# Vector-engine ordering in the edge-grouping stage: one-hot (`ohs`) buffer reuse between `spread` and `slot`

A Trainium2 kernel in raw Bass, reviewed for correctness before it was run.

## The reference

~~~python
import numpy as np
import jax
import jax.numpy as jnp
def _softmax(x, axis=-1):
    return jax.nn.softmax(x, axis=axis)
def _gelu(x):
    return jax.nn.gelu(x, approximate=True)
def _silu(x):
    return jax.nn.silu(x)
def _sigmoid(x):
    return jax.nn.sigmoid(x)
def _layernorm(x, axis=-1, eps=1e-05):
    m = jnp.mean(x, axis=axis, keepdims=True)
    v = jnp.var(x, axis=axis, keepdims=True)
    return (x - m) / jnp.sqrt(v + eps)
def _scatter_add(tgt, idx, src, axis=0):
    return tgt.at[idx].add(src)
def _segment_sum(src, seg, n):
    return jax.ops.segment_sum(src, seg, n)
kernel_name = 'mk_gps_d1_gnn_r16_ed1417'
def setup_inputs(seed: int=0):
    np.random.seed(seed)
    _w = jnp.asarray
    def _rec_inputs():
        import jax
        import jax.numpy as jnp
        _gk = jax.random.key(seed)
        x = -0.0003713 + 1 * jax.random.normal(jax.random.fold_in(_gk, 1), (3125, 256), jnp.float32)
        _s = jax.random.randint(jax.random.fold_in(_gk, 2), (25000,), 0, 3125, jnp.int32)
        _d = jax.random.randint(jax.random.fold_in(_gk, 3), (25000,), 0, 3125, jnp.int32)
        _loop = jnp.arange(3125, dtype=jnp.int32)
        src = jnp.concatenate([_s, _d, _loop])
        dst = jnp.concatenate([_d, _s, _loop])
        _o = jnp.argsort(dst, stable=True)
        src = src[_o]
        dst = dst[_o]
        edge_weight = jax.random.uniform(jax.random.fold_in(_gk, 12), (53125,), jnp.float32, 0.0, 0.999999)
        return (x, src, dst, edge_weight)
    x, src, dst, edge_weight = _rec_inputs()
    def _L0_gnn_setup():
        import jax, jax.numpy as jnp
        import numpy as np
        N = 3125
        E = 50000
        D = 256
        HD = 128
        LAYERS = 2
        HEADS = 4
        def _spmm(row, col, val, x):
            return jax.ops.segment_sum(val[:, None] * x[col], row, num_segments=N)
        key = jax.random.key(seed)
        ks = jax.random.split(key, 6)
        inputs_emb = jax.random.normal(ks[0], (N, D), dtype=jnp.float32)
        edge_row = jax.random.randint(ks[1], (E,), 0, N, dtype=jnp.int32)
        edge_col = jax.random.randint(ks[2], (E,), 0, N, dtype=jnp.int32)
        edge_val = jax.random.uniform(ks[3], (E,), dtype=jnp.float32)
        W0 = jax.random.normal(ks[4], (HD, D), dtype=jnp.float32) * (1.0 / np.sqrt(D))
        b0 = jnp.zeros((HD,), dtype=jnp.float32)
        W1 = jax.random.normal(ks[5], (HD, HD), dtype=jnp.float32) * (1.0 / np.sqrt(HD))
        b1 = jnp.zeros((HD,), dtype=jnp.float32)
        return {'inputs_emb': inputs_emb, 'W0': W0, 'b0': b0, 'W1': W1, 'b1': b1, 'edge_val': edge_val, 'edge_row': edge_row, 'edge_col': edge_col}
    _L0_gnn_all = _L0_gnn_setup()
    _L0_gnn_in = {k: v for k, v in _L0_gnn_all.items() if k in ('W0', 'b0', 'W1', 'b1')}
    del _L0_gnn_all
    def _L0_mix_setup():
        import jax, jax.numpy as jnp
        import numpy as np
        import math
        EMBED = 256
        HEADS = 4
        HEAD_DIM = EMBED // HEADS
        OUT_DIM = 256
        LN_EPS = 1e-05
        def _qkv_init(key):
            spread = math.sqrt(3.0 / EMBED)
            gain, delta = (0.01, 0.01)
            w = jax.random.uniform(key, (EMBED, EMBED), minval=-spread, maxval=spread) * gain
            return w + delta * jnp.eye(EMBED, dtype=w.dtype)
        def _layer_norm(x, g, b):
            mu = jnp.mean(x, axis=-1, keepdims=True)
            var = jnp.mean(jnp.square(x - mu), axis=-1, keepdims=True)
            return (x - mu) * jax.lax.rsqrt(var + LN_EPS) * g + b
        def _split_heads(x, B, S):
            return x.reshape(B, S, HEADS, HEAD_DIM).transpose(0, 2, 1, 3)
        key = jax.random.key(seed)
        ks = jax.random.split(key, 6)
        seq = jax.random.normal(ks[0], (4, 512, EMBED), dtype=jnp.float32)
        wq = _qkv_init(ks[1])
        wk = _qkv_init(ks[2])
        wv = _qkv_init(ks[3])
        bound = 1.0 / math.sqrt(EMBED)
        wo = jax.random.uniform(ks[4], (OUT_DIM, EMBED), minval=-bound, maxval=bound)
        bo = jax.random.uniform(ks[5], (OUT_DIM,), minval=-bound, maxval=bound)
        ln_k_g = jnp.ones((HEAD_DIM,), jnp.float32)
        ln_k_b = jnp.zeros((HEAD_DIM,), jnp.float32)
        ln_v_g = jnp.ones((HEAD_DIM,), jnp.float32)
        ln_v_b = jnp.zeros((HEAD_DIM,), jnp.float32)
        return {'seq': seq, 'wq': wq, 'wk': wk, 'wv': wv, 'wo': wo, 'bo': bo, 'ln_k_g': ln_k_g, 'ln_k_b': ln_k_b, 'ln_v_g': ln_v_g, 'ln_v_b': ln_v_b}
    _L0_mix_all = _L0_mix_setup()
    _L0_mix_in = {k: v for k, v in _L0_mix_all.items() if k in ('wq', 'wk', 'wv', 'wo', 'bo', 'ln_k_g', 'ln_k_b', 'ln_v_g', 'ln_v_b')}
    del _L0_mix_all
    def _L0_ffn_setup():
        import math
        import jax, jax.numpy as jnp
        import numpy as np
        CAPACITY_FACTOR = 1.25
        key = jax.random.key(seed)
        ks = jax.random.split(key, 5)
        B, L, D, F, E = (8, 512, 256, 1024, 8)
        h = jax.random.normal(ks[0], (B, L, D), dtype=jnp.float32)
        gate_w = jax.random.normal(ks[1], (D, E), dtype=jnp.float32) * 0.02
        gate_b = jnp.zeros((E,), dtype=jnp.float32)
        w1 = jax.random.normal(ks[2], (E, D, F), dtype=jnp.float32) * (1.0 / math.sqrt(D))
        b1 = jnp.zeros((E, F), dtype=jnp.float32)
        w2 = jax.random.normal(ks[3], (E, F, D), dtype=jnp.float32) * (1.0 / math.sqrt(F))
        b2 = jnp.zeros((E, D), dtype=jnp.float32)
        return {'h': h, 'gate_w': gate_w, 'gate_b': gate_b, 'w1': w1, 'b1': b1, 'w2': w2, 'b2': b2}
    _L0_ffn_all = _L0_ffn_setup()
    _L0_ffn_in = {k: v for k, v in _L0_ffn_all.items() if k in ('gate_w', 'gate_b', 'w1', 'b1', 'w2', 'b2')}
    del _L0_ffn_all
    return {'x': x, 'src': src, 'dst': dst, 'edge_weight': edge_weight, 'L0_gnn_W0': _L0_gnn_in['W0'], 'L0_gnn_b0': _L0_gnn_in['b0'], 'L0_gnn_W1': _L0_gnn_in['W1'], 'L0_gnn_b1': _L0_gnn_in['b1'], 'L0_mix_wq': _L0_mix_in['wq'], 'L0_mix_wk': _L0_mix_in['wk'], 'L0_mix_wv': _L0_mix_in['wv'], 'L0_mix_wo': _L0_mix_in['wo'], 'L0_mix_bo': _L0_mix_in['bo'], 'L0_mix_ln_k_g': _L0_mix_in['ln_k_g'], 'L0_mix_ln_k_b': _L0_mix_in['ln_k_b'], 'L0_mix_ln_v_g': _L0_mix_in['ln_v_g'], 'L0_mix_ln_v_b': _L0_mix_in['ln_v_b'], 'L0_ffn_gate_w': _L0_ffn_in['gate_w'], 'L0_ffn_gate_b': _L0_ffn_in['gate_b'], 'L0_ffn_w1': _L0_ffn_in['w1'], 'L0_ffn_b1': _L0_ffn_in['b1'], 'L0_ffn_w2': _L0_ffn_in['w2'], 'L0_ffn_b2': _L0_ffn_in['b2']}
def reference(x, src, dst, edge_weight, L0_gnn_W0, L0_gnn_b0, L0_gnn_W1, L0_gnn_b1, L0_mix_wq, L0_mix_wk, L0_mix_wv, L0_mix_wo, L0_mix_bo, L0_mix_ln_k_g, L0_mix_ln_k_b, L0_mix_ln_v_g, L0_mix_ln_v_b, L0_ffn_gate_w, L0_ffn_gate_b, L0_ffn_w1, L0_ffn_b1, L0_ffn_w2, L0_ffn_b2):
    import jax
    import jax.numpy as jnp
    def _L0_gnn_ref(inputs_emb, W0, b0, W1, b1, edge_val, edge_row, edge_col):
        import jax, jax.numpy as jnp
        import numpy as np
        N = 3125
        E = 50000
        D = 256
        HD = 128
        LAYERS = 2
        HEADS = 4
        def _spmm(row, col, val, x):
            return jax.ops.segment_sum(val[:, None] * x[col], row, num_segments=N)
        weights = [(W0, b0), (W1, b1)]
        h = _spmm(edge_row, edge_col, edge_val, inputs_emb)
        head_outs = []
        for _ in range(HEADS):
            outputs = h
            layer_outs = []
            for l, (W, b) in enumerate(weights):
                z = _spmm(edge_row, edge_col, edge_val, outputs)
                AxW = jax.nn.softmax(z @ W.T + b, axis=1)
                outputs = AxW if l == 0 else jnp.concatenate([AxW, AxW], axis=1)
                layer_outs.append(AxW)
            head_outs.append(jnp.concatenate(layer_outs, axis=1) + h)
        final = jnp.mean(jnp.stack(head_outs), axis=0)
        return jnp.tanh(final)
    def _L0_mix_ref(seq, wq, wk, wv, wo, bo, ln_k_g, ln_k_b, ln_v_g, ln_v_b):
        import jax, jax.numpy as jnp
        import numpy as np
        import math
        EMBED = 256
        HEADS = 4
        HEAD_DIM = EMBED // HEADS
        OUT_DIM = 256
        LN_EPS = 1e-05
        def _qkv_init(key):
            spread = math.sqrt(3.0 / EMBED)
            gain, delta = (0.01, 0.01)
            w = jax.random.uniform(key, (EMBED, EMBED), minval=-spread, maxval=spread) * gain
            return w + delta * jnp.eye(EMBED, dtype=w.dtype)
        def _layer_norm(x, g, b):
            mu = jnp.mean(x, axis=-1, keepdims=True)
            var = jnp.mean(jnp.square(x - mu), axis=-1, keepdims=True)
            return (x - mu) * jax.lax.rsqrt(var + LN_EPS) * g + b
        def _split_heads(x, B, S):
            return x.reshape(B, S, HEADS, HEAD_DIM).transpose(0, 2, 1, 3)
        B, S, _ = seq.shape
        q = _split_heads(seq @ wq.T, B, S)
        k = _split_heads(seq @ wk.T, B, S)
        v = _split_heads(seq @ wv.T, B, S)
        k = _layer_norm(k, ln_k_g, ln_k_b)
        v = _layer_norm(v, ln_v_g, ln_v_b)
        kv = jnp.einsum('bhsd,bhse->bhde', k, v) / S
        ga = jnp.einsum('bhsd,bhde->bhse', q, kv)
        ga = ga.transpose(0, 2, 1, 3).reshape(B, S, EMBED)
        return ga @ wo.T + bo
    def _L0_ffn_ref(h, gate_w, gate_b, w1, b1, w2, b2):
        import math
        import jax, jax.numpy as jnp
        import numpy as np
        CAPACITY_FACTOR = 1.25
        B, L, D = h.shape
        E = gate_w.shape[1]
        T = B * L
        C = max(1, math.ceil(CAPACITY_FACTOR * T / E))
        x = h.reshape(T, D)
        logits = x @ gate_w + gate_b
        probs = jax.nn.softmax(logits, axis=-1)
        idx = jnp.argmax(probs, axis=-1)
        prb = jnp.take_along_axis(probs, idx[:, None], axis=1)[:, 0]
        one_hot = jax.nn.one_hot(idx, E, dtype=jnp.float32)
        pos = (jnp.cumsum(one_hot, axis=0) * one_hot).sum(-1).astype(jnp.int32) - 1
        kept = pos < C
        pos_safe = jnp.where(kept, pos, C)
        buf = jnp.zeros((E, C, D), dtype=h.dtype).at[idx, pos_safe].set(x, mode='drop')
        hmid = jax.nn.relu(jnp.einsum('ecd,edf->ecf', buf, w1) + b1[:, None, :])
        ybuf = jnp.einsum('ecf,efd->ecd', hmid, w2) + b2[:, None, :]
        pos_g = jnp.minimum(pos, C - 1)
        y_tok = ybuf[idx, pos_g] * (prb * kept)[:, None]
        y = y_tok.reshape(B, L, D)
        y = jnp.nan_to_num(y, nan=0.0, posinf=10000.0, neginf=-10000.0)
        return y
    xn = _layernorm(x, axis=-1)
    x = x + _L0_gnn_ref(xn, L0_gnn_W0, L0_gnn_b0, L0_gnn_W1, L0_gnn_b1, edge_weight, src, dst) + _L0_mix_ref(xn[None], L0_mix_wq, L0_mix_wk, L0_mix_wv, L0_mix_wo, L0_mix_bo, L0_mix_ln_k_g, L0_mix_ln_k_b, L0_mix_ln_v_g, L0_mix_ln_v_b)[0]
    x = x + _L0_ffn_ref(_layernorm(x, axis=-1)[None], L0_ffn_gate_w, L0_ffn_gate_b, L0_ffn_w1, L0_ffn_b1, L0_ffn_w2, L0_ffn_b2)[0]
    return x
_drawn_inputs = setup_inputs
def setup_inputs(seed=0):
    import zlib
    import numpy as np
    out = dict(_drawn_inputs(seed))
    spreads = {'L0_gnn_b0': (0.0, 2.0),
     'L0_gnn_b1': (0.0, 2.0),
     'L0_mix_ln_k_g': (1.0, 0.6),
     'L0_mix_ln_k_b': (0.0, 0.8),
     'L0_mix_ln_v_g': (1.0, 0.6),
     'L0_mix_ln_v_b': (0.0, 0.8),
     'L0_ffn_gate_b': (0.0, 0.1),
     'L0_ffn_b1': (0.0, 0.8),
     'L0_ffn_b2': (0.0, 0.606)}
    factors = {'L0_gnn_W0': 15.929,
     'L0_gnn_W1': 64.0,
     'L0_mix_wq': 8.0,
     'L0_mix_wk': 8.0,
     'L0_mix_wv': 7.797,
     'L0_mix_wo': 7.79,
     'L0_mix_bo': 3.949}
    for name, (base, spread) in spreads.items():
        noise = np.random.default_rng([zlib.crc32(name.encode()), seed]).standard_normal(out[name].shape)
        drawn = base * np.exp(spread * noise) if base else spread * noise
        out[name] = jnp.asarray(drawn.astype(out[name].dtype))
    for name, factor in factors.items():
        out[name] = (out[name] * factor).astype(out[name].dtype)
    return out
~~~

## The kernel before

This version failed with a data race:

~~~text
RaceCondition: Single-core race (core 0)
WRITE(work) without proper synchronization with prior op READ(work) which is DVE instruction #109, but this WRITE is only synchronized with DVE instructions through #103.
Prior Instruction I-2981 : DVE TensorTensor out=[dt.bfloat16@V_set+1800:[[4500, 128], [1, 450]]] in=[dt.bfloat16@work_set+1412:[[2560, 128], [2, 9], [18, 25], [1, 2]], dt.bfloat16@P01_set+8550:[[12800, 128], [2, 9], [0, 25], [1, 2]]] op=AluOpType.mult  update:S[s_pay]++1
Current Instruction I-2982 : DVE TensorTensor out=[dt.bfloat16@work_set+1412:[[2560, 128], [1, 450]]] in=[dt.bfloat16@P01_set+9450:[[12800, 128], [1, 450]], dt.bfloat16@P01_set+6336:[[12800, 128], [0, 25], [1, 18]]] op=AluOpType.is_equal  update:S[s_dve]++1
~~~

Parts that the change does not touch are left out, as marked.

~~~python
from contextlib import ExitStack, contextmanager
import concourse.bass as bass
from concourse import mybir
from concourse.alu_op_type import AluOpType as ALU
F32 = mybir.dt.float32
BF16 = mybir.dt.bfloat16
F16 = mybir.dt.float16
I32 = mybir.dt.int32
ACT = mybir.ActivationFunctionType
AX_X = mybir.AxisListType.X
ds = bass.ds
N = 3125
E = 53125
D = 256
H = 128
P = 128
NT = 25
NE = 8
CAPX = 489
XS = 512
F = 1024
NH = 8
HD = 64
FMAX = 3.4028234663852886e38
LAST = N - (NT - 1) * P
NP = NT * P
NR = 25
NG = NT * NR
EP = 125
ET = E // EP
WC = 18
WIN = P * WC
SW = NR * WC
GT = 5
MAGIC = float(1.5 * 2 ** 23)
CHUNK = 391
EPS = 1e-5
NWL = 18
NTR = 23
KV_AT = [2] * 8 + [1] * 9 + [0] * 8
KV_DONE = 19
NORMED_AT = [0] * 19 + [4, 4, 4, 4, 4, 5]
PARTS = ((0, 8, 0, 2), (8, 16, 2, 4), (16, NR, 4, 7))
DW = 3
SLOTS = 5
def ge(eng, semaphore, value):
    if not isinstance(value, int) or value > 0:
        eng.wait_ge(semaphore, value)
def graph_program(nc, a, out):
    ctx = ExitStack()
    with ctx:
        def sb(name, shape, dt=F32):
            return ctx.enter_context(nc.sbuf_tensor(name, shape, dt))
        def sem(name):
            return ctx.enter_context(nc.semaphore(name))
        def dram(name, shape, dt=F32):
            return nc.dram_tensor(name, shape, dt, kind="Internal").ap()
# ... lines 58 to 61 left out
        XN = sb("XN", [P, NT, D])
        HT = sb("HT", [P, 2, NP])
        ADJ = sb("ADJ", [P, SLOTS, NP])
        P01 = sb("P01", [P, NT, D])
        Y = sb("Y", [P, NT, H])
        work = sb("work", [P, SLOTS, D])
        V = sb("V", [P, 2, 5 * SW], BF16)
# ... lines 69 to 133 left out
        KC = adjf[:, 0:NT * 512].rearrange("p (t n) -> p t n", t=NT)
# ... lines 135 to 141 left out
        M = sb("M", [P, 2, D])
# ... lines 143 to 156 left out
        LT = p01[0:NE, 0:NP]
        LG = yf[:, 0:NT * NE].rearrange("p (t e) -> p t e", e=NE)
# ... lines 159 to 173 left out
        G = P01
# ... lines 175 to 186 left out
        ps = ctx.enter_context(nc.psum_tensor("ps", [P, 8, 512], F32))
# ... lines 188 to 200 left out
        s_rankrd = sem("s_rankrd")
        s_pay = sem("s_pay")
        s_slotted = sem("s_slotted")
        s_recrd = sem("s_recrd")
# ... lines 205 to 289 left out
        def _(sp):
# ... lines 291 to 329 left out
            for half_n in range(2):
                for j in range(NT):
                    ge(sp, s_tile, half_n * NT + j - SLOTS + 1)
                    sp.dma_start(ADJ[:, j % SLOTS, 0:4 * CHUNK], adj_dram[j, :, half_n * 4 * CHUNK:(half_n + 1) * 4 * CHUNK]).then_inc(s_ald[j % SLOTS], 16)
            for l in (0, 1):
# ... lines 335 to 408 left out
        def _(act):
            act.wait_ge(s_wt, NTR)
            for to, bank in ((wkvT[:, 0, :], ps[:, 4, :]), (wkvT[:, 1, :], ps[:, 5, :]),
                             (woT, ps[:, 6, :].rearrange("p (r n) -> p r n", r=2)), (W0T[:, :, :], ps[:, 7, 0:2 * P].rearrange("p (r n) -> p r n", r=2)),
                             (W1T[:, :], ps[:, 7, 2 * P:3 * P]), (b1T[:, :, :], ps[:, 7, 3 * P:3 * P + 64].rearrange("p (f e) -> p f e", e=NE))):
                nc.scalar.copy(to, bank).then_inc(s_wtc, 1)
            act.wait_ge(s_var, 1)
            nc.scalar.activation(lnr[:, :], lnb[:, :], ACT.Sqrt).then_inc(s_root, 1)
            act.wait_ge(s_constv, 1)
            def kv(m):
                act.wait_ge(phase["mixa", "turned"], m + 1)
                nc.scalar.copy(work[:, 0, :], ps[:, 4, 0:D]).then_inc(phase["mixa", "xt"], 1)
                act.wait_ge(phase["mixa", "prod"], m + 1)
                nc.scalar.copy(KC[:, m, :], ps[:, 5, :])
                ge(act, s_sq, m)
                for h in range(NH):
                    head = nc.scalar.activation(sq[:, 0, h * HD:(h + 1) * HD], ps[:, 5, h * HD:(h + 1) * HD], ACT.Square,
                                                accum_out=hvar[:, m * NH + h:m * NH + h + 1])
                head.then_inc(s_sq, 1)
            m = 0
            for j in range(NT):
                for _ in range(KV_AT[j]):
                    kv(m)
                    m += 1
                if j == KV_DONE:
                    act.wait_ge(s_hvar, 1)
                    nc.scalar.activation(hrs[:, :], hvar[:, :], ACT.Sqrt).then_inc(s_hroot, 1)
                act.wait_ge(s_slotted, j + 1)
                nc.scalar.copy(recs[:, :, j * NR:(j + 1) * NR], ps[:, 2 + j % 2, 0:5 * NR].rearrange("p (f s) -> p f s", f=5)).then_inc(s_recrd, 1)
            def weigh(j, k, c):
                g0, g1 = PARTS[c][0:2]
                act.wait_ge(s_hot, (j * len(PARTS) + c) * 2 + 1)
                for g in range(g0 + DW, g1):
                    nc.scalar.activation(bc[k][:, g, :], bc[k][:, g, :], ACT.Copy, scale=recs[:, 2, j * NR + g:j * NR + g + 1]).then_inc(s_wgt, 1)
            def evac(j, slot, c):
                if c == 0:
                    ge(act, s_ast[slot], 16 * (j // 2))
                for q in range(*PARTS[c][2:4]):
                    w = min(4, NR - 4 * q)
                    act.wait_ge(s_bmm, j * NR + 4 * q + w)
                    dst = ADJ[:, slot, :].rearrange("p (r g) -> p r g", g=NR)[:, :, 4 * q:4 * q + w]
                    nc.scalar.copy(dst, ps[:, q, 0:w * P].rearrange("p (g r) -> p r g", r=P)).then_inc(s_bev, 1)
            for c in range(len(PARTS)):
                weigh(0, 0, c)
            for j in range(NT):
                for c in range(len(PARTS)):
                    if j < NT - 1:
                        weigh(j + 1, 1 - j % 2, c)
                    evac(j, j % 2, c)
                    if c == 1:
                        act.wait_ge(phase["mixb", "turned"], j + 1)
                        nc.scalar.copy(work[:, 0, :], ps[:, 7, 0:D]).then_inc(phase["mixb", "xt"], 1)
            for half in range(2):
                act.wait_ge(s_tile, (half + 1) * NT)
                for dd in range(2):
                    for q in range(4):
                        c = (half * 4 + q) * CHUNK
                        nc.scalar.copy(HT[:, dd, c:c + CHUNK], ps[:, dd * 4 + q, 0:CHUNK]).then_inc(s_acc, 1)
            for l in (0, 1):
                if l == 1:
                    for j in range(NT):
                        act.wait_ge(s_sum[0], j + 1)
                        nc.scalar.activation(work[:, j % SLOTS, 0:H], work[:, j % SLOTS, 0:H], ACT.Tanh).then_inc(s_tanh[0], 1)
                act.wait_ge(s_zt[l], NT)
                for q in range(8):
                    c = q * CHUNK
                    if l == 0:
                        nc.scalar.activation(HT[:, 0, c:c + CHUNK], ps[:, q, 0:CHUNK], ACT.Identity, bias=cols[:, 0:1]).then_inc(s_z[l], 1)
                    else:
                        nc.scalar.copy(HT[:, 0, c:c + CHUNK], ps[:, q, 0:CHUNK]).then_inc(s_z[l], 1)
                def ex(j):
                    s = j % SLOTS
                    act.wait_ge(s_nm[l], j + 1)
                    ge(act, s_sm[0] if l == 0 else s_sum[1], j - SLOTS + 1)
                    nc.scalar.activation(work[:, s, 0:H], ps[:, s % 3, 0:H], ACT.Exp, bias=nmx[:, s:s + 1],
                                         accum_out=rsum[:, s:s + 1]).then_inc(s_ex[l], 1)
                ex(0)
                for j in range(NT):
                    if j + 1 < NT:
                        ex(j + 1)
                    if l == 1:
                        act.wait_ge(s_sum[1], j + 1)
                        nc.scalar.activation(P01[:, j, H:2 * H], P01[:, j, H:2 * H], ACT.Tanh).then_inc(s_tanh[1], 1)
            act.wait_ge(s_var, 2)
            nc.scalar.activation(lnr[:, :], lnb[:, :], ACT.Sqrt).then_inc(s_root, 1)
            def logits(c):
                w = min(NP - c * 512, 512)
                act.wait_ge(phase["gate", "prod"], c + 1)
                nc.scalar.copy(LT[:, c * 512:c * 512 + w], ps[0:NE, c % 2, 0:w]).then_inc(phase["gate", "read"], 1)
            for j in range(NT):
                act.wait_ge(phase["gate", "turned"], j + 1)
                nc.scalar.copy(HT[:, :, j * P:(j + 1) * P], ps[:, 2 + j % SLOTS, 0:D].rearrange("p (c n) -> p c n", c=2)).then_inc(phase["gate", "xt"], 1)
                if j % 4 == 3 and j > 4:
                    logits(j // 4 - 1)
            logits(5)
            logits(6)
            act.wait_ge(s_exp8, 1)
            nc.scalar.activation(ta8, tb8, ACT.Exp).then_inc(s_exp8, 1)
            def rows_out(e, s):
                for c in range(2):
                    act.wait_ge(s_xbt, 2 * e + c + 1)
                    nc.scalar.copy(xbT[:, s, c, :], ps[:, c, :]).then_inc(s_xbv, 1)
            def hidden(e):
                for f in range(8):
                    act.wait_ge(s_hid, 8 * e + f + 1)
                    if f == 0:
                        ge(act, s_y, 4 * e)
                    nc.scalar.activation(hmT[:, f, 0:CAPX], ps[:, 2 + f % 3, 0:CAPX], ACT.Relu, bias=b1T[:, f, ds(e, 1)]).then_inc(s_hidv, 1)
            rows_out(0, 0)
            hidden(0)
            rows_out(1, 1)
            with act.Fori(1, NE // 2) as i:
                hidden(i * 2 - 1)
                rows_out(i * 2, 0)
                hidden(i * 2)
                rows_out(i * 2 + 1, 1)
            hidden(NE - 1)
        @block.vector
        def _(dve):
            v = nc.vector
            chain = [0]
            def link(ins):
                chain[0] += 1
                ins.then_inc(s_dve, 1)
                dve.wait_ge(s_dve, chain[0])
            def norm_scale(n):
                me, se, mo, so = bst[:, :, 1], bst[:, :, 2], bst[:, :, 4], bst[:, :, 5]
                link(v.tensor_tensor(lnm[:, :], me, mo, ALU.add))
                link(v.tensor_scalar(lnm[:, :], lnm[:, :], 0.5, None, ALU.mult))
                link(v.tensor_tensor(lna[:, :], me, mo, ALU.subtract))
                link(v.scalar_tensor_tensor(out=lna[:, :], in0=lna[:, :], scalar=0.25, in1=lna[:, :], op0=ALU.mult, op1=ALU.mult))
                link(v.tensor_tensor(lnb[:, :], se, so, ALU.add))
                link(v.scalar_tensor_tensor(out=lnb[:, :], in0=lnb[:, :], scalar=1.0 / D, in1=lna[:, :], op0=ALU.mult, op1=ALU.add))
                v.tensor_scalar(lnb[:, :], lnb[:, :], EPS, None, ALU.add).then_inc(s_var, 1)
                dve.wait_ge(s_root, n + 1)
                link(v.reciprocal(lna[:, :], lnr[:, :]))
                link(v.tensor_tensor(lna[:, :], lna[:, :], lnb[:, :], ALU.mult))
                link(v.tensor_tensor(lnr[:, :], lnr[:, :], lna[:, :], ALU.add))
                link(v.tensor_scalar(lnr[:, :], lnr[:, :], 0.5, None, ALU.mult))
                link(v.reciprocal(lnr[:, :], lnr[:, :]))
            dve.wait_ge(s_const, 1)
            link(v.tensor_copy(thr[:, :], ints[:, 0:NT]))
            dve.wait_ge(s_dst, 16)
            link(v.tensor_copy(samp, dflat.rearrange("p (k r) -> p k r", r=25)[:, :, 0]))
            link(v.tensor_tensor(cmp.rearrange("p (j k) -> p j k", k=17), samp.unsqueeze(1).to_broadcast([EP, NT, 17]),
                                 thr[0:EP, :].unsqueeze(2).to_broadcast([EP, NT, 17]), ALU.is_lt))
            v.tensor_reduce(cnt, cmp.rearrange("p (j k) -> p j k", k=17), AX_X, ALU.add).then_inc(s_cnt0, 1)
            dve.wait_ge(s_const, 9)
            v.tensor_copy(iota_n[:, :], ints[:, 32:32 + P])
            v.tensor_copy(iota_k[:, :], ints[:, 256:256 + 2 * P])
            v.tensor_copy(iota_s, ints[:, 512:512 + SW])
            v.tensor_scalar(fresh, ints[:, 1024:1024 + SW], 1.0, None, ALU.min)
            v.tensor_copy(before[:, :], before_f)
            v.tensor_copy(ident_b[:, :], ident[:, :])
            v.tensor_copy(ones_b[:, :], ones_f[:, :]).then_inc(s_constv, 1)
            dve.wait_ge(s_constv, 1)
            dve.wait_ge(s_tot0, 1)
            link(v.tensor_scalar(base_f, ps[0:1, 0, 0:NT], 25.0, -25.0, ALU.mult, ALU.add))
            v.tensor_scalar(base_i[:, :], base_f, 0.0, float(E - WIN), ALU.max, ALU.min).then_inc(s_base, 1)
            dve.wait_ge(s_x, 32)
            for j in range(NT):
                v.bn_stats(bst[:, j, :], X1[:, j, :]).then_inc(s_stats, 1)
            dve.wait_ge(s_wtc, 6)
            for c in range(2):
                link(v.tensor_reduce(hm[:, c, :], wkvT[:, c, :].rearrange("p (h d) -> p h d", d=HD), AX_X, ALU.add))
                link(v.tensor_scalar(hm[:, c, :], hm[:, c, :], 1.0 / HD, None, ALU.mult))
                w = wkvT[:, c, :].rearrange("p (h d) -> p h d", d=HD)
                link(v.tensor_tensor(w, w, hm[:, c, :].unsqueeze(2).to_broadcast([P, NH, HD]), ALU.subtract))
            v.memset(zpad[:, :], 0.0).then_inc(s_wtv, 1)
            dve.wait_ge(s_stats, NT)
            norm_scale(0)
            for j in range(NT):
                v.tensor_scalar(XN[:, j, :], X1[:, j, :], lnm[:, j:j + 1], lnr[:, j:j + 1], ALU.subtract, ALU.mult).then_inc(s_xn, 1)
            def prepare(g):
                c0, c1 = g * GT * WC, (g + 1) * GT * WC
                n = slice(c0, c1)
                dve.wait_ge(s_win[g], 16 * 3 * GT)
                v.tensor_copy(srcf[:, n], src_w[:, n])
                v.tensor_copy(pay[:, 2, n], val_w[:, n])
                link(v.tensor_copy(tmp[:, n], dst_w[:, n]))
                v.tensor_scalar(quo[:, n], srcf[:, n], 1.0 / NR, 0.5 / NR - 0.5, ALU.mult, ALU.add)
                v.tensor_tensor(val_w[:, n], val_w[:, n], pay[:, 2, n], ALU.subtract)
                link(v.tensor_tensor(row[:, n].rearrange("p (t c) -> p t c", c=WC), tmp[:, n].rearrange("p (t c) -> p t c", c=WC),
                                     thr[:, g * GT:(g + 1) * GT].unsqueeze(2).to_broadcast([P, GT, WC]), ALU.subtract))
                v.tensor_scalar(quo[:, n], quo[:, n], MAGIC, MAGIC, ALU.add, ALU.subtract)
                v.tensor_copy(pay[:, 3, n], val_w[:, n])
                link(v.scalar_tensor_tensor(out=tmp[:, n], in0=row[:, n], scalar=float(P - 1), in1=row[:, n], op0=ALU.subtract, op1=ALU.mult))
                v.scalar_tensor_tensor(out=srcf[:, n], in0=quo[:, n], scalar=-float(NR), in1=srcf[:, n], op0=ALU.mult, op1=ALU.add)
                v.tensor_tensor(pay[:, 4, n], val_w[:, n], pay[:, 3, n], ALU.subtract)
                link(v.tensor_scalar(tmp[:, n], tmp[:, n], 0.0, 64.0, ALU.is_gt, ALU.mult))
                v.tensor_copy(pay[:, 0, n], row[:, n])
                v.tensor_copy(pay[:, 1, n], quo[:, n])
                link(v.tensor_tensor(grp[:, n], tmp[:, n], srcf[:, n], ALU.add))
            def spread(j):
                oh = ohs[j % 2].rearrange("p (s c) -> p s c", c=WC)
                link(v.tensor_tensor(oh, iota_s.rearrange("p (s c) -> p s c", c=WC),
                                     grp[:, j * WC:(j + 1) * WC].unsqueeze(1).to_broadcast([P, NR, WC]), ALU.is_equal))
                ge(dve, s_rank, j - 1)
                v.tensor_tensor_scan(out=scan[j % 2], data0=fresh, data1=ohs[j % 2], initial=0.0, op0=ALU.mult, op1=ALU.add).then_inc(s_scan, 1)
            def slot(j):
                b = j % 2
                rk = rank[:, j * WC:(j + 1) * WC]
                dve.wait_ge(s_rank, j + 1)
                link(v.tensor_tensor(prod[b], ps[:, b, 0:SW], ohs[b], ALU.mult))
                with nc.allow_low_precision(reason="one term of each sum is not zero, and ranks are whole numbers"):
                    link(v.tensor_reduce(rk, prod[b].rearrange("p (s c) -> p c s", c=WC), AX_X, ALU.add))
                ge(dve, s_slotted, j - 1)
                v.tensor_tensor(ohk[b].rearrange("p (c k i) -> p c k i", k=P, i=2),
                                iota_k[:, :].rearrange("p (k i) -> p k i", i=2).unsqueeze(1).to_broadcast([P, WC // 2, P, 2]),
                                rk.rearrange("p (c i) -> p c i", i=2).unsqueeze(2).to_broadcast([P, WC // 2, P, 2]), ALU.is_equal)
                for f in range(5):
                    last = v.tensor_tensor(V[:, b, f * SW:(f + 1) * SW].rearrange("p (c s i) -> p c s i", s=NR, i=2),
                                           ohs[b].rearrange("p (s c i) -> p c s i", c=WC // 2, i=2),
                                           pay[:, f, j * WC:(j + 1) * WC].rearrange("p (c i) -> p c i", i=2).unsqueeze(2).to_broadcast([P, WC // 2, NR, 2]),
                                           ALU.mult)
                last.then_inc(s_pay, 1)
            def head_scale():
                dve.wait_ge(s_sq, NT)
                link(v.tensor_scalar(hvar[:, :], hvar[:, :], 1.0 / HD, EPS, ALU.mult, ALU.add))
                v.engine_nop().then_inc(s_hvar, 1)
                dve.wait_ge(s_hroot, 1)
                link(v.reciprocal(hta, hrs[:, :]))
                link(v.tensor_tensor(hta, hta, hvar[:, :], ALU.mult))
                link(v.tensor_tensor(hrs[:, :], hrs[:, :], hta, ALU.add))
                link(v.tensor_scalar(hrs[:, :], hrs[:, :], 0.5, None, ALU.mult))
                link(v.reciprocal(hrs[:, :], hrs[:, :]))
            def normed(m):
                ge(dve, s_kvt, m - 2)
                v.tensor_tensor(khat[:, m % 3, :].rearrange("p (h d) -> p h d", d=HD), KC[:, m, :].rearrange("p (h d) -> p h d", d=HD),
                                hrs[:, m * NH:(m + 1) * NH].unsqueeze(2).to_broadcast([P, NH, HD]), ALU.mult).then_inc(s_khat, 1)
            m = 0
            for j in range(NT):
                if j % GT == 0:
                    prepare(j // GT)
                spread(j)
                if j == KV_DONE:
                    head_scale()
                for _ in range(NORMED_AT[j]):
                    normed(m)
                    m += 1
                if j:
                    slot(j - 1)
            slot(NT - 1)
            link(v.tensor_scalar(grp, rank, 1.0, None, ALU.min))
            v.scalar_tensor_tensor(out=grp, in0=rank, scalar=float(P), in1=grp, op0=ALU.is_le, op1=ALU.mult, accum_out=found[:, :]).then_inc(s_found, 1)
            dve.wait_ge(s_found, 2)
            link(v.tensor_scalar(prow[:, :], ps[0:1, 0, 0:1], float(E), 1.0, ALU.is_lt, ALU.add))
            v.tensor_copy(rounds[:, :], prow[:, :]).then_inc(s_rounds, 1)
            dve.wait_ge(s_recrd, NT)
            link(v.tensor_tensor(recs[:, 2, :], recs[:, 2, :], recs[:, 3, :], ALU.add))
            link(v.tensor_tensor(recs[:, 2, :], recs[:, 2, :], recs[:, 4, :], ALU.add))
            dve.wait_ge(s_gv, 1)
            link(v.tensor_copy(gvb[:, :, :], ps[:, 7, 2 * P:2 * P + 2 * HD].rearrange("p (a e) -> p a e", e=HD)))
            dve.wait_ge(s_kvt, NT)
            for c in range(2):
                sv = ps[:, 6, c * P:(c + 1) * P].rearrange("p (h d) -> p h d", d=HD)
                g_v = gvb[:, 0, :].unsqueeze(1).to_broadcast([P, 2, HD])
                b_v = gvb[:, 1, :].unsqueeze(1).to_broadcast([P, 2, HD])
                t = work[:, 0, 0:P].rearrange("p (h d) -> p h d", d=HD)
                u = work[:, 1, 0:P].rearrange("p (h d) -> p h d", d=HD)
                k2 = kvp[:, c, :].rearrange("p (h d) -> p h d", d=HD)
                link(v.tensor_tensor(k2, ps[:, 4 + c, 0:P].rearrange("p (h d) -> p h d", d=HD), g_v, ALU.mult))
                link(v.tensor_copy(kvc[:, c, 0:1], ps[:, 7, c:c + 1]))
                link(v.tensor_scalar(t, b_v, kvc[:, c, 0:1], None, ALU.mult))
                link(v.tensor_tensor(k2, k2, t, ALU.add))
                link(v.tensor_scalar(k2, k2, cols[:, 1:2], None, ALU.mult))
                link(v.tensor_tensor(t, sv, g_v, ALU.mult))
                link(v.tensor_scalar(u, b_v, float(N), None, ALU.mult))
                link(v.tensor_tensor(t, t, u, ALU.add))
                link(v.tensor_scalar(t, t, cols[:, 2:3], None, ALU.mult))
                link(v.tensor_tensor(k2, k2, t, ALU.add))
                link(v.tensor_scalar(k2, k2, 1.0 / N, None, ALU.mult))
                link(v.memset(kvp[0:HD, c, HD:P], 0.0))
                link(v.memset(kvp[HD:P, c, 0:HD], 0.0))
            v.engine_nop().then_inc(s_kvp, 1)
            def pairs(j):
                k = j % 2
                for c, (g0, g1, _, _) in enumerate(PARTS):
                    if j >= 2:
                        dve.wait_ge(s_bmm, (j - 2) * NR + g1)
                        if c == 1:
                            mixed(j - 2)
                    gw = g0 + DW
                    for g in range(g0, gw):
                        n = j * NR + g
                        v.tensor_scalar(bc[k][:, g, :], iota_n[:, :], recs[:, 0, n:n + 1], recs[:, 2, n:n + 1], ALU.is_equal, ALU.mult)
                    for to, field, a0 in ((bc, 0, gw), (br, 1, g0)):
                        v.tensor_tensor(to[k][:, a0:g1, :], iota_n[:, :].unsqueeze(1).to_broadcast([P, g1 - a0, P]),
                                        recs[:, field, j * NR + a0:j * NR + g1].unsqueeze(2).to_broadcast([P, g1 - a0, P]),
                                        ALU.is_equal).then_inc(s_hot, 1)
            def mixed(j):
                dve.wait_ge(phase["mixb", "prod"], j + 1)
                v.tensor_tensor(X1[:, j, :], X1[:, j, :], ps[:, 7, D:2 * D], ALU.add).then_inc(phase["mixb", "read"], 1)
            pairs(0)
            dve.wait_ge(s_t1, 1)
            v.tensor_copy(work[:, 0, :], ps[:, 0, 0:D])
            v.tensor_copy(work[:, 1, :], ps[:, 1, 0:D]).then_inc(s_t1v, 1)
            dve.wait_ge(s_m, 1)
            v.tensor_copy(M[:, 0, :], ps[:, 2, 0:D])
            v.tensor_copy(M[:, 1, :], ps[:, 3, 0:D]).then_inc(s_mv, 1)
            for j in range(1, NT):
                pairs(j)
            mixed(NT - 2)
            mixed(NT - 1)
            with more_rounds(dve):
                dve.wait_ge(s_bmm, NG)
                dve.wait_ge(s_ast[1], 16 * (NT // 2))
                dve.wait_ge(m_iota, 1)
                v.tensor_copy(e_iota, e_int)
                dve.wait_ge(m_load, 48)
                v.tensor_copy(e_srcf, e_src)
                v.tensor_copy(e_dstf, e_dst).then_inc(m_prep, 1)
                dve.wait_ge(m_prep, 1)
                dve.sem_inc(m_add, 1)
                dve.sem_inc(m_tile, 1)
                with dve.Fori(0, NT) as j:
                    with dve.Fori(0, ET) as c:
                        dve.wait_ge(m_mm, j * ET + c + 1)
                        v.tensor_scalar(e_dot, iota_n[0:EP, :], e_dstf[:, ds(c, 1)], e_val[:, ds(c, 1)], ALU.is_equal, ALU.mult)
                        v.tensor_scalar(e_row, e_iota[0:EP, :], e_srcf[:, ds(c, 1)], None, ALU.is_equal).then_inc(m_pair, 1)
                    dve.wait_ge(m_mm, j * ET + ET + 1)
                    dve.wait_ge(m_pair, j * ET + ET)
                    v.tensor_scalar(e_dstf, e_dstf, float(P), None, ALU.subtract).then_inc(m_prep, 1)
                    dve.wait_ge(m_kept, j + 1)
                    v.tensor_copy(ADJ[:, 0, 0:8 * CHUNK].rearrange("p (q n) -> p q n", q=8), ps[:, :, 0:CHUNK]).then_inc(m_add, 1)
                    dve.wait_ge(m_prep, j + 2)
            dve.wait_ge(s_bmm, NG)
            v.memset(HT[:, :, 8 * CHUNK:NP], 0.0).then_inc(s_tail, 1)
            for j in range(NT):
                dve.wait_ge(phase["hn", "turned"], j + 1)
                v.tensor_copy(XN[:, j, :], ps[:, j % 7, 0:D])
                v.tensor_copy(Y[:, j, :], ps[:, j % 7, D:D + H]).then_inc(phase["hn", "read"], 1)
            for l in (0, 1):
                def mx(j):
                    s = j % SLOTS
                    dve.wait_ge(phase[f"sm{l}", "turned"], j + 1)
                    ge(dve, s_ex[l], j - SLOTS + 1)
                    v.tensor_reduce(nmx[:, s:s + 1], ps[:, s % 3, 0:H], AX_X, ALU.max, negate=True).then_inc(s_nm[l], 1)
                def scaled(j):
                    s = j % SLOTS
                    dve.wait_ge(s_ex[l], j + 1)
                    v.reciprocal(rrec[:, s:s + 1], rsum[:, s:s + 1]).then_inc(s_rr[l], 1)
                    dve.wait_ge(s_rr[l], j + 1)
                    o = P01[:, j, l * H:(l + 1) * H]
                    if l == 0:
                        v.tensor_scalar(o, work[:, s, 0:H], rrec[:, s:s + 1], None, ALU.mult).then_inc(s_sm[0], 1)
                    else:
                        v.scalar_tensor_tensor(out=o, in0=work[:, s, 0:H], scalar=rrec[:, s:s + 1], in1=XN[:, j, H:2 * H],
                                               op0=ALU.mult, op1=ALU.add).then_inc(s_sum[1], 1)
                mx(0)
                for j in range(NT):
                    if j + 1 < NT:
                        mx(j + 1)
                    scaled(j)
                if l == 0:
                    def summed(j):
                        if j < SLOTS:
                            dve.wait_ge(s_sm[0], NT)
                        else:
                            dve.wait_ge(s_x1h, j - SLOTS + 1)
                        v.tensor_tensor(work[:, j % SLOTS, 0:H], P01[:, j, 0:H], XN[:, j, 0:H], ALU.add).then_inc(s_sum[0], 1)
                    def added0(j):
                        dve.wait_ge(s_tanh[0], j + 1)
                        v.tensor_tensor(X1[:, j, 0:H], X1[:, j, 0:H], work[:, j % SLOTS, 0:H], ALU.add).then_inc(s_x1h, 1)
                    summed(0)
                    for j in range(NT):
                        if j + 1 < NT:
                            summed(j + 1)
                        added0(j)
            def added(j):
                dve.wait_ge(s_tanh[1], j + 1)
                v.tensor_tensor(X1[:, j, H:2 * H], X1[:, j, H:2 * H], P01[:, j, H:2 * H], ALU.add).then_inc(s_x1, 1)
            def stats(j):
                dve.wait_ge(s_x1, j + 1)
                v.bn_stats(bst[:, j, :], X1[:, j, :]).then_inc(s_stats, 1)
            dve.wait_ge(s_x1h, NT)
            added(0)
            for j in range(NT):
                if j + 1 < NT:
                    added(j + 1)
                stats(j)
            dve.wait_ge(s_stats, 2 * NT)
            norm_scale(1)
            for j in range(NT):
                v.tensor_scalar(XN[:, j, :], X1[:, j, :], lnm[:, j:j + 1], lnr[:, j:j + 1], ALU.subtract, ALU.mult).then_inc(s_xn2, 1)
            dve.wait_ge(phase["gate", "back"], NT)
            link(v.tensor_copy(LG[:, :, :], ps[:, 7, 0:NT * NE].rearrange("p (t e) -> p t e", e=NE)))
            best, total, eid, pos, keep = (rt[:, i, :] for i in range(5))
            def wide(t):
                return t.unsqueeze(2).to_broadcast([P, NT, NE])
            iota8 = iota_n[:, 0:NE].unsqueeze(1).to_broadcast([P, NT, NE])
# ... lines 800 to 829 left out
            def yblock(e, s):
                for c in range(4):
                    n = min(P, CAPX - c * P)
                    dve.wait_ge(s_y, 4 * e + c + 1)
                    if c == 0:
                        ge(dve, s_yst[s], 16 * ((e - s) // 2) if isinstance(e, int) else yblock.turns)
                    v.tensor_tensor(ybs[0:n, s, c, :], ps[0:n, 5 + c % 2, 0:D], b2_b[0:n, ds(e * D, D)], ALU.add).then_inc(s_yv, 1)
            link(v.memset(ybs, 0.0))
# ... lines 838 to 870 left out
        def _(pe):
# ... lines 872 to 890 left out
            def ranks(j):
# ... lines 892 to 894 left out
                if j < 2:
                    pe.wait_ge(s_base, 1)
                ge(pe, s_pay, j - 1)
                o = ps[:, b, 0:SW]
                nc.tensor.matmul(o, before[:, :], sc[:, :, WC - 1:WC].to_broadcast([P, NR, WC]), start=True, stop=False)
                nc.tensor.matmul(o, ident_b[:, :], scan[b], start=False, stop=True).then_inc(s_rank, 1)
            def slots(j):
                b = j % 2
                k = ohk[b].rearrange("p (c k i) -> p c k i", k=P, i=2)
                p = V[:, b, :].rearrange("p (f c s i) -> p f c s i", f=5, s=NR, i=2)
                pe.wait_ge(s_pay, j + 1)
                ge(pe, s_recrd, j - 1)
                for c in range(WC):
                    last = nc.tensor.matmul(ps[:, 2 + b, 0:5 * NR], k[:, c // 2, :, c % 2], p[:, :, c // 2, :, c % 2], start=(c == 0), stop=(c == WC - 1))
                last.then_inc(s_slotted, 1)
            def turn(m):
                pe.wait_ge(s_xn, m + 1)
                ge(pe, phase["mixa", "xt"], m)
                flip(ps[:, 4, 0:P], XN[:, m, 0:P])
                flip(ps[:, 4, P:2 * P], XN[:, m, P:2 * P]).then_inc(phase["mixa", "turned"], 1)
            def product(m):
                pe.wait_ge(phase["mixa", "xt"], m + 1)
                ge(pe, s_sq, m)
                for i in range(4):
                    for c in range(2):
# ... lines 920 to 967 left out
            for j in range(NT):
                k = j % 2
                weighed = 0
                for g in range(NR):
# ... lines 972 to 981 left out
                    if g == 11:
                        ge(pe, phase["mixb", "read"], j)
                        flip(ps[:, 7, 0:P], XN[:, j, 0:P])
                        flip(ps[:, 7, P:2 * P], XN[:, j, P:2 * P]).then_inc(phase["mixb", "turned"], 1)
# ... lines 986 to 1006 left out
            for half in range(2):
                ge(pe, s_acc, half * 8)
                for j in range(NT):
                    pe.wait_ge(s_ald[j % SLOTS], (half * (NT // SLOTS) + j // SLOTS + 1) * 16)
# ... lines 1011 to 1017 left out
            for j in range(NT):
                b = j % 7
                ge(pe, phase["hn", "read"], j - 6)
                t = [HT[:, c, j * P:(j + 1) * P] for c in range(2)]
                flip(ps[:, b, 0:P], t[0])
# ... lines 1023 to 1026 left out
            for l in (0, 1):
# ... lines 1028 to 1036 left out
                for j in range(NT):
                    pe.wait_ge(s_z[l], min(max(3, (j * P + P - 1) // CHUNK + 1), 8))
                    ge(pe, s_ex[l], j - 1)
                    o = ps[:, j % SLOTS % 3, 0:H]
                    t = HT[:, 0, j * P:(j + 1) * P]
# ... lines 1042 to 1047 left out
            def logits(c):
                w = min(NP - c * 512, 512)
                pe.wait_ge(phase["gate", "xt"], min(4 * c + 4, NT))
                ge(pe, phase["gate", "read"], c - 1)
                o = ps[0:NE, c % 2, 0:w]
                for k in range(2):
                    nc.tensor.matmul(o, gate_w[:, k, :], HT[:, k, c * 512:c * 512 + w], start=(k == 0), stop=False)
                nc.tensor.matmul(o, gate_b, ones_f[0:1, :].unsqueeze(1).to_broadcast([1, w // P, P]), start=False, stop=True).then_inc(phase["gate", "prod"], 1)
            for j in range(NT):
                pe.wait_ge(s_xn2, j + 1)
                ge(pe, phase["gate", "xt"], j - SLOTS + 1)
                flip(ps[:, 2 + j % SLOTS, 0:P], XN[:, j, 0:P])
                flip(ps[:, 2 + j % SLOTS, P:2 * P], XN[:, j, P:2 * P]).then_inc(phase["gate", "turned"], 1)
# ... lines 1061 to 1072 left out
            def rows_in(e, s, loaded):
                pe.wait_ge(s_wl[s], loaded)
                ge(pe, s_xbv, 2 * e)
                for c in range(2):
                    for b in range(4):
                        last = flip(ps[:, c, b * P:(b + 1) * P], xbs[:, s, b, c * P:(c + 1) * P])
                    last.then_inc(s_xbt, 1)
            def up(e, s):
                pe.wait_ge(s_xbv, 2 * e + 2)
                for f in range(8):
                    ge(pe, s_hidv, 8 * e + f - 2)
                    for c in range(2):
                        last = nc.tensor.matmul(ps[:, 2 + f % 3, 0:CAPX], w1s[:, s, c, f * P:(f + 1) * P], xbT[:, s, c, 0:CAPX],
                                                start=(c == 0), stop=(c == 1))
                    last.then_inc(s_hid, 1)
            def down(e, s):
                pe.wait_ge(s_hidv, 8 * e + 8)
                for c in range(4):
                    n = min(P, CAPX - c * P)
                    ge(pe, s_yv, 4 * e + c - 1)
                    o = ps[0:n, 5 + c % 2, 0:D]
                    for f in range(8):
# ... lines 1095 to 1111 left out
_INS = ["x", "src", "dst", "edge_weight", "L0_gnn_W0", "L0_gnn_b0", "L0_gnn_W1", "L0_gnn_b1", "L0_mix_wq", "L0_mix_wk", "L0_mix_wv",
        "L0_mix_wo", "L0_mix_bo", "L0_mix_ln_k_g", "L0_mix_ln_k_b", "L0_mix_ln_v_g", "L0_mix_ln_v_b", "L0_ffn_gate_w", "L0_ffn_gate_b",
        "L0_ffn_w1", "L0_ffn_b1", "L0_ffn_w2", "L0_ffn_b2"]
def kernel(**inputs):
# ... lines 1116 to 1120 left out
    for name in _INS:
        v = np.ascontiguousarray(inputs[name])
        arrays[f"in_{name}"] = v
        aps[name] = nc.dram_tensor(f"in_{name}", v.shape, mybir.dt.from_np(v.dtype), kind="ExternalInput").ap()
    out = nc.dram_tensor("out_0", (N, D), F32, kind="ExternalOutput").ap()
# ... lines 1126 to 1129 left out
~~~

## The change

The edge-grouping stage runs as a pipeline on the Vector engine: `spread(j)` builds a one-hot tile and its running count, and `slot(j-1)` turns ranks from the PE into `ohk` and `V` for the slotting matmuls. The one-hot tile is double-buffered in `work`, so `spread(j)` writes the half that `slot(j-2)` read. The change makes `spread(j)` wait for `s_pay` to reach `j - 1`, the completion of the last multiply of `slot(j-2)`, before it overwrites that half.

~~~diff
--- before.py
+++ after.py
@@ -600,8 +600,9 @@
                 v.tensor_copy(pay[:, 1, n], quo[:, n])
                 link(v.tensor_tensor(grp[:, n], tmp[:, n], srcf[:, n], ALU.add))
             def spread(j):
                 oh = ohs[j % 2].rearrange("p (s c) -> p s c", c=WC)
+                ge(dve, s_pay, j - 1)
                 link(v.tensor_tensor(oh, iota_s.rearrange("p (s c) -> p s c", c=WC),
                                      grp[:, j * WC:(j + 1) * WC].unsqueeze(1).to_broadcast([P, NR, WC]), ALU.is_equal))
                 ge(dve, s_rank, j - 1)
                 v.tensor_tensor_scan(out=scan[j % 2], data0=fresh, data1=ohs[j % 2], initial=0.0, op0=ALU.mult, op1=ALU.add).then_inc(s_scan, 1)
~~~

## The check

The check is the build for the chip, then a run in the instruction-level simulator with its race detector on. The run must end, and the outputs must be finite and agree with the reference within bounds. The ways it can end:

A. it passes
B. a data race: two accesses to the same memory (SBUF, PSUM or DRAM) that nothing orders, a PSUM bank conflict among them
C. a semaphore race: a wait that different increments can meet, or an increment or clear that is not ordered with a wait and can change what the wait sees
D. deadlock or hang: instructions wait on each other for ever, whether the build finds the cycle, the simulator stops, or the run times out
E. NaN or inf turns up in an output or on the way
F. wrong values: finite, but they differ from the reference by more than the check allows
G. a read of memory that was never written or still holds another tile's data, or an access out of bounds
H. the build refuses the kernel: no space, an operand or instruction that the hardware rules do not allow, or a check of the builder such as low-precision accumulation
I. the chip stops the program with an error

## The review, before the run

**The reported race.** `slot(j-2)` ends with five multiplies that read `ohs[b]`, and only the last increments `s_pay`. `spread(j)` then writes the same half. Program order on the Vector engine does not order these two; the Trainium skill's "VectorE: DVE Perf Modes" says that its drain is no data fence. The new `ge(dve, s_pay, j - 1)` closes this:
- After `slot(j-2)`, `s_pay` is exactly `j - 1`.
- That slot was issued in iteration `j - 1`, so the wait can always be met.
- For j = 0 and 1, `ge` emits nothing, and both halves are fresh.
- `s_pay` has one incrementing engine and only grows.

**Other buffers in this loop, found safe.**
- `scan[j % 2]`: the PE reads it in `ranks(j-2)`, and `ge(dve, s_rank, j - 1)` covers that.
- PSUM banks 0 and 1: `ranks(j)` waits `s_pay >= j - 1`, so `slot(j-2)` has read the bank.
- `ohk` and `V`: `ge(dve, s_slotted, j - 1)` waits for the matmuls of `slots(j-2)`.
- PSUM banks 2 and 3: `slots(j)` waits `s_recrd >= j - 1`.
- `prod` and `rk`: both writes are linked before their readers run.
- `prepare(g)`: it works on columns `g*90..g*90+89`, which no earlier `slot` reads. The offsets in the race message (`grp` from 6300, `pay` from 6750, `iota_s` at 9450) fit disjoint arrays.
- Layout: the printed patterns `[2,9],[18,25],[1,2]` match the `(c s i)` order that the PE uses. Ranks are small whole numbers, exact in bf16 up to 256.
- `work[:, 0, :]` (ACT transposes) ends at bf16 element 511, and `ohs` starts at 1412.

**Waits across engines at `KV_DONE = 19`: the least trusted place.** The earlier run stopped at j = 2, so nothing later has been exercised. The Vector loop body is `spread(j)`, then `if j == KV_DONE: head_scale()`, then `normed`, then `if j: slot(j - 1)`. In iteration 19, `head_scale()` therefore comes before `slot(18)`.

`head_scale` first waits `s_sq >= 25`. That can be met: `KV_AT` sums to 25 by ACT iteration 16, whose preceding wait needs only `s_slotted >= 16`. It then raises `s_hvar` and stops at `dve.wait_ge(s_hroot, 1)`.

The shown increment of `s_hroot` is ACT's Sqrt, at the top of ACT iteration 19. To get there ACT must finish iteration 18, which contains `act.wait_ge(s_slotted, j + 1)`, that is `s_slotted >= 19`. The nineteenth increment comes from `slots(18)` on the PE, which starts with `pe.wait_ge(s_pay, j + 1)`, that is `s_pay >= 19`. The nineteenth increment of `s_pay` is the last multiply of `slot(18)`. That call stands behind `head_scale` in the Vector engine's own stream.

At that point `s_pay` is 18 and `slots(18)` needs 19, `s_slotted` is 18 and ACT waits for 19, and `s_hroot` is 0 and DVE waits for 1.

| Semaphore | Value | Waited for |
|---|---|---|
| `s_pay` | 18 (slots 0 to 17) | 19, by PE |
| `s_slotted` | 18 | 19, by ACT |
| `s_hroot` | 0 | 1, by DVE |

This is a closed cycle DVE → ACT → PE → DVE. No buffer depth or timing breaks it. The lag of one iteration is what puts `slot(18)` behind `head_scale`. Moving ACT's Sqrt to the top of its iteration 18 would break the cycle.

**Could something fail sooner?** Iterations 2 to 18 repeat one pattern whose hazards are closed above. The remaining risk is aliasing in the omitted declarations. Later stages (`pairs`, softmax, experts) are not reached.

Chances: A 4%, B 7%, C 1%, D 84%, E 0.5%, F 2%, G 0.5%, H 0.5%, I 0.5%.

Forecast: D

## The result

The version deadlocked.

~~~text
DeadlockException: Deadlock detected!
simulate(): machine quiescent with 19 timeline(s) still parked — deadlock:
  core 0 I-1002: parked on SemWait { wait: SyncWait { sync_type: semaphore, id: 119, ant_name: Some("s_slotted"), wait_mode: sem_ge_imm, wait_value: Some(1), wait_reg: None }, receive_overhead_ns: 8 }
  core 0 I-1004: parked on DeviceAcquire { device: Engine { engine: Activation, component: WAIT_STAGE }, role: OTHER, parts: DeviceParts { mask: 65535, mode: 0 } }
  core 0 I-1006: parked on DeviceAcquire { device: Engine { engine: Activation, component: WAIT_STAGE }, role: OTHER, parts: DeviceParts { mask: 65535, mode: 0 } }
  core 0 I-1008: parked on DeviceAcquire { device: Engine { engine: Activation, component: WAIT_STAGE }, role: OTHER, parts: DeviceParts { mask: 65535, mode: 0 } }
  core 0 I-1009: parked on DeviceAcquire { device: Engine { engine: Activation, component: WAIT_STAGE }, role: OTHER, parts: DeviceParts { mask: 65535, mode: 0 } }
  core 0 I-1010: parked on DeviceAcquire { device: Engine { engine: Activation, component: WAIT_STAGE }, role: OTHER, parts: DeviceParts { mask: 65535, mode: 0 } }
  core 0 I-1011: parked on DeviceAcquire { device: Engine { engine: Activation, component: WAIT_STAGE }, role: OTHER, parts: DeviceParts { mask: 65535, mode: 0 } }
  core 0 I-1012: parked on DeviceAcquire { device: Engine { engine: Activation, component: ISSUE_QUEUE }, role: OTHER, parts: DeviceParts { mask: 65535, mode: 0 } }
  core 0 I-1012: parked on DeviceAcquire { device: Engine { engine: Activation, component: WAIT_STAGE }, role: OTHER, parts: DeviceParts { mask: 65535, mode: 0 } }
  core 0 I-292: parked on SemWait { wait: SyncWait { sync_type: semaphore, id: 126, ant_name: Some("s_bev"), wait_mode: sem_ge_imm, wait_value: Some(7), wait_reg: None }, receive_overhead_ns: 0 }
  core 0 I-3004: parked on SemWait { wait: SyncWait { sync_type: semaphore, id: 116, ant_name: Some("s_rank"), wait_mode: sem_ge_imm, wait_value: Some(3), wait_reg: None }, receive_overhead_ns: 7 }
  core 0 I-3006: parked on DeviceAcquire { device: Engine { engine: DVE, component: WAIT_STAGE }, role: OTHER, parts: DeviceParts { mask: 65535, mode: 0 } }
  core 0 I-3008: parked on DeviceAcquire { device: Engine { engine: DVE, component: WAIT_STAGE }, role: OTHER, parts: DeviceParts { mask: 65535, mode: 0 } }
  core 0 I-5520: parked on SemWait { wait: SyncWait { sync_type: semaphore, id: 147, ant_name: Some("mixa_xt"), wait_mode: sem_ge_imm, wait_value: Some(3), wait_reg: None }, receive_overhead_ns: 12 }
[cut]
~~~

## The repair

A later version passed the same check. Against the failing version:

~~~diff
--- before.py
+++ after.py
@@ -419,28 +419,32 @@
                 act.wait_ge(phase["mixa", "turned"], m + 1)
                 nc.scalar.copy(work[:, 0, :], ps[:, 4, 0:D]).then_inc(phase["mixa", "xt"], 1)
                 act.wait_ge(phase["mixa", "prod"], m + 1)
                 nc.scalar.copy(KC[:, m, :], ps[:, 5, :])
                 ge(act, s_sq, m)
                 for h in range(NH):
                     head = nc.scalar.activation(sq[:, 0, h * HD:(h + 1) * HD], ps[:, 5, h * HD:(h + 1) * HD], ACT.Square,
                                                 accum_out=hvar[:, m * NH + h:m * NH + h + 1])
                 head.then_inc(s_sq, 1)
+            def kept(j):
+                act.wait_ge(s_slotted, j + 1)
+                nc.scalar.copy(recs[:, :, j * NR:(j + 1) * NR], ps[:, 2 + j % 2, 0:5 * NR].rearrange("p (f s) -> p f s", f=5)).then_inc(s_recrd, 1)
             m = 0
             for j in range(NT):
                 for _ in range(KV_AT[j]):
                     kv(m)
                     m += 1
                 if j == KV_DONE:
                     act.wait_ge(s_hvar, 1)
                     nc.scalar.activation(hrs[:, :], hvar[:, :], ACT.Sqrt).then_inc(s_hroot, 1)
-                act.wait_ge(s_slotted, j + 1)
-                nc.scalar.copy(recs[:, :, j * NR:(j + 1) * NR], ps[:, 2 + j % 2, 0:5 * NR].rearrange("p (f s) -> p f s", f=5)).then_inc(s_recrd, 1)
+                if j:
+                    kept(j - 1)
+            kept(NT - 1)
             def weigh(j, k, c):
                 g0, g1 = PARTS[c][0:2]
                 act.wait_ge(s_hot, (j * len(PARTS) + c) * 2 + 1)
                 for g in range(g0 + DW, g1):
                     nc.scalar.activation(bc[k][:, g, :], bc[k][:, g, :], ACT.Copy, scale=recs[:, 2, j * NR + g:j * NR + g + 1]).then_inc(s_wgt, 1)
             def evac(j, slot, c):
                 if c == 0:
                     ge(act, s_ast[slot], 16 * (j // 2))
                 for q in range(*PARTS[c][2:4]):
~~~

## Which parts matter

Each of these was run through the same check:

- only the part of the repair at lines 428 to 428 (from `m = 0`) of the failing version: deadlocked, as before

## Why

**What the tool reports.** The first line is a wait for `s_slotted` 1, and the instruction ids that follow it are parked on the Activation engine. ACT's only wait of that value is `act.wait_ge(s_slotted, j + 1)` at j = 0. (`ge(dve, s_slotted, j - 1)` in `slot(2)` asks for the same value, but it stands behind the wait at which DVE is parked.) `KV_AT[0]` is 2, so ACT has run `kv(0)` and `kv(1)` and raised `mixa_xt` to 2. The line with `mixa_xt`, wait value 3, is taken to be PE's, since in the printed code only `turn` and `product` wait on that semaphore.

The DVE line waits for `s_rank` 3. The first such wait in DVE order is `dve.wait_ge(s_rank, j + 1)` in `slot(2)`, in DVE trip 3. DVE has therefore finished `slot(0)` and `slot(1)`, and `s_pay` is 2.

**Code order.**
- ACT: `kv(0)`, `kv(1)`, then the wait for `s_slotted` 1. `kv(2)` comes after it, in trip 1.
- PE: `ranks(0)` and `ranks(1)` come before the park, because DVE has passed its wait for `s_rank` 2. `slots(0)` comes after the park. It needs only `s_pay >= 1`, which holds, and its `ge(pe, s_recrd, j - 1)` emits nothing at j = 0. Had it stood before the park, `s_slotted` would be 1.

**The cycle.** PE waits for the third `mixa_xt`, which `kv(2)` gives. `kv(2)` stands behind ACT's wait for `s_slotted` 1. That increment comes from `slots(0)`, which stands behind PE's wait. ACT takes the result of slot j in its own trip j, while PE issues at least `slots(0)` only after work that needs the next trip's `kv`. DVE and the wait on `s_bev` are held up behind this cycle and are not part of it.

**The change under review.** `ge(dve, s_pay, j - 1)` is not in the cycle. In `spread(3)` it asks for 2 and was passed. The earlier race report is gone and this run went further. The earlier run stopped before it could show the deadlock.

**A second cycle, not reached.** In DVE trip 19, `head_scale()` waits for `s_hroot` and precedes `slot(18)`. ACT's Sqrt stands behind its trip-18 wait for `s_slotted` 19, which needs `slots(18)`, hence `slot(18)`. By the printed code this would also deadlock, but no run shows it.

**The repair.** The working lines are `if j:` / `kept(j - 1)` in place of the two old lines, and `kept(NT - 1)` after the loop. ACT trip 1 now runs `kv(2)` and `kv(3)` before it waits for `s_slotted` 1, so PE can pass and reach `slots(0)`. The highest `s_slotted` wait ahead of the Sqrt in ACT trip 19 is now 18, which `slot(17)` feeds, so the second cycle is broken too.

It is a cure. Every wait keeps its value and only its place moves. `s_recrd` still rises once per slot, and `slots(j)` still waits for `s_recrd` to reach j - 1 before it writes its bank again.

The definition of `kept` alone, the part at line 428, adds a function nobody calls, and that run deadlocked as before.

**Not settled.** PE's main loop is not printed. Whether PE parked in `product(2)` or `turn(3)` is open; both wait for 3. The tool text is also cut.

## On a chip

A chip would hang as well: the waits of ACT and PE are each met by an instruction that stands behind the other's wait, and no timing changes that. The Trainium skill's "TensorE: Matmul & The Clock Gate" says that ACT and DVE queues are strict FIFO and that matmuls stay in program order, and "Debugging Trainium Hangs" lists an unsatisfiable set of semaphore waits as a cause of hangs. No chip run is shown.

## The review in hindsight

The letter was right, but the cycle it rested on is not the one the run hit. The review placed the deadlock at DVE trip 19, through `s_hroot`. The run stopped with ACT in its trip 0 and DVE in `slot(2)`. The `head_scale` cycle holds by the printed lines, and the same repair breaks it, but it lay further on.

The step that went wrong is "Iterations 2 to 18 repeat one pattern whose hazards are closed above". The earlier sentence, "The earlier run stopped at j = 2, so nothing later has been exercised", is true of DVE but does not say how far ACT had come. The trip count of DVE was taken as progress for all engines. The race report showed that DVE had reached `spread(2)`. It did not show that `act.wait_ge(s_slotted, j + 1)` had ever been met.

The list of safe items covered buffers, and never asked what ACT's wait in trip 0 holds back. The printed code shows that `kv(2)` stands behind it and that `turn(3)` and `product(2)` need `kv(2)`. The remaining question was where PE issues `slots(0)` among them. Those lines are left out, so the cycle could not be proved by reading, but it could have been marked as open.

The suggested remedy, moving the Sqrt one trip up, leaves ACT's trip-0 wait where it is, so it would not have freed this run (not run).

## What to carry to other kernels

When one stage of a pipeline across engines lags by a trip, check whether every engine consuming its result lags too, and what its wait holds back if it does not. List, for each wait, what stands behind it in that engine's stream, and start at the first trip. A race report from one engine says how far that engine came; it does not show that every first wait of the other engines can be met. After a race is cured, trace the whole loop again from trip 0.
